# A change to a kernel

A Trainium2 kernel in raw Bass. Each change is traced through the code before it is run; then its result is given, and at the end why.

## The inputs

The reference program's inputs, by name, type and shape:

~~~text
x: float32 [128, 64, 128]
ctx_1024: float32 [128, 64, 128]
mask_1x1xSxS2_if1: int32 [1, 1, 64, 64]
mask_BxS2_if1: int32 [128, 64]
g_xattn: float32 [4]
g_ffn: float32 [4]
L0_xattn_Wq: float32 [128, 128]
L0_xattn_Wk: float32 [128, 128]
L0_xattn_Wv: float32 [128, 128]
L0_xattn_Wp: float32 [128, 128]
L0_xattn_bp: float32 [128]
L0_ffn_ln_gamma: float32 [128]
L0_ffn_ln_beta: float32 [128]
L0_ffn_router_w: float32 [8, 128]
L0_ffn_gate_up_w: float32 [8, 768, 128]
L0_ffn_down_w: float32 [8, 128, 384]
L0_ffn_shared_gate_up_w: float32 [256, 128]
L0_ffn_shared_down_w: float32 [128, 128]
L1_xattn_Wq: float32 [128, 128]
L1_xattn_bq: float32 [128]
L1_xattn_Wk: float32 [128, 128]
L1_xattn_bk: float32 [128]
L1_xattn_Wv: float32 [128, 128]
L1_xattn_bv: float32 [128]
L1_xattn_Wo: float32 [128, 128]
L1_xattn_bo: float32 [128]
L1_ffn_gate_w: float32 [8, 128]
L1_ffn_gate_b: float32 [8]
L1_ffn_rms_w: float32 [8]
L1_ffn_w1: float32 [8, 128, 256]
L1_ffn_b1: float32 [8, 256]
L1_ffn_w2: float32 [8, 256, 128]
L1_ffn_b2: float32 [8, 128]
L2_xattn_w_q: float32 [128, 128]
L2_xattn_w_k: float32 [128, 128]
L2_xattn_w_v: float32 [128, 128]
L2_xattn_w_o: float32 [128, 128]
L2_ffn_weight: float32 [128, 128]
L2_ffn_bias: float32 [128]
L3_xattn_Wq: float32 [16, 128, 8]
L3_xattn_bq: float32 [16, 8]
L3_xattn_Wk: float32 [16, 128, 8]
L3_xattn_bk: float32 [16, 8]
L3_xattn_Wv: float32 [16, 128, 8]
L3_xattn_bv: float32 [16, 8]
L3_xattn_Wo: float32 [128, 128]
L3_xattn_bo: float32 [128]
L3_ffn_router_w: float32 [8, 128]
L3_ffn_w1: float32 [8, 512, 128]
L3_ffn_b1: float32 [8, 512]
L3_ffn_w2: float32 [8, 128, 512]
L3_ffn_b2: float32 [8, 128]
~~~

## The kernel

This version passes the check below. Parts that the changes do not touch are left out, as marked.

~~~python
from contextlib import ExitStack
import numpy as np
import concourse.bass as bass
from concourse import mybir
F32 = mybir.dt.float32
F16 = mybir.dt.float16
BF16 = mybir.dt.bfloat16
F8 = mybir.dt.float8e4
I32 = mybir.dt.int32
ALU = mybir.AluOpType
ACT = mybir.ActivationFunctionType
AX = mybir.AxisListType.X
# ... lines 13 to 15 left out
TOK = BATCH * SEQ
TILES = TOK // P
LT = 4
CW = LT * P
CHUNKS = TILES // LT
NP = CHUNKS + 1
NK = CHUNKS + 2
NS = TILES + 2
NT = TILES + 1
# ... lines 25 to 30 left out
K0 = 4
# ... lines 32 to 38 left out
GT = 8
NG = TILES // GT
# ... lines 41 to 50 left out
def program(nc, a, out):
    xg = nc.dram_tensor("xg", (XROWS, XW), F32, kind="Internal").ap()
    yg = nc.dram_tensor("yg", (YROWS, D), F32, kind="Internal").ap()
    with ExitStack() as ctx:
# ... lines 55 to 62 left out
        x_sb = sb("x_sb", [P, (TILES + LT) * D])
# ... lines 64 to 132 left out
        tokc = sb("tokc", [P, TILES])
# ... lines 134 to 139 left out
        msel = sb("msel", [P, NG, 2, GT, E], BF16)
# ... lines 141 to 144 left out
        mpos = sb("mpos", [P, NG, 2, GT])
        posi = sb("posi", [P, NG, 2, GT], I32)
# ... lines 147 to 174 left out
        s_ps, s_max, s_sub, p_ok, t_ps, pt_ok, pv_ps, rd_ok, at_sb = map(
            sem, ("s_ps", "s_max", "s_sub", "p_ok", "t_ps", "pt_ok", "pv_ps", "rd_ok", "at_sb"))
# ... lines 177 to 199 left out
        CREDITED = [pt_ok, s_sub, t_ps, pv_ps, at_sb, y_ps, x_up, s_ps,
# ... lines 201 to 228 left out
        def _(sp):
# ... lines 230 to 233 left out
            x_tiles = x_sb[:, 0:TILES * D].rearrange("p (t d) -> p t d", d=D)
# ... lines 235 to 325 left out
            def experts(lay):
# ... lines 327 to 332 left out
                if lay == 0:
                    sp.wait_ge(m["sc_done"], 16 * 2 * TILES)
                else:
                    for k in range(4):
                        sp.wait_ge(m[f"sd{k}"], 16 * 2 * GT * (NG // 4))
# ... lines 338 to 370 left out
        def _(pool):
            e = pool
            for s in CREDITED:
                e.sem_inc(s, K0)
# ... lines 375 to 378 left out
            fill(x_sb[:, TILES * D:], 0.0)
# ... lines 380 to 396 left out
            assert n_init[0] == N_INIT
            def ln(ph, i, u):
                n = val(i, u, 1, ph * NP + 1)
                e.wait_ge(ln_mv, n)
                e.tensor_tensor(ve[:, :], mv[:, :, 1], eps[:, :], ALU.add).then_inc(ln_eps, 1)
                e.wait_ge(ln_eps, n)
                e.tensor_tensor(rstd[:, :], ve[:, :], mhalf[:, :], ALU.pow).then_inc(ln_rstd, 1)
            def rope(i, u, k, dst, cos, sin, done, j):
                e.wait_ge(q_ev, val(i, u, 5, j + 2))
                e.tensor_tensor(dst, dst, cos, ALU.mult).then_inc(rope1, 1)
                rot = kv_rot[:, :].rearrange("p (a b) -> p a b", b=cos.shape[-1])
                e.tensor_tensor(rot, rot, sin, ALU.mult).then_inc(rope1, 1)
                e.wait_ge(rope1, val(i, u, 4, 2 * k + 2))
                e.tensor_tensor(dst, dst, rot, ALU.add).then_inc(done, 1)
            def rope_k(i, u):
                rope(i, u, 0, v3(kT[:, :], 8), cosk[:, :].rearrange("p (a b) -> p a b", a=1).broadcast_to([P, 8, SEQ]),
                     sink[:, :].rearrange("p (a b) -> p a b", a=1).broadcast_to([P, 8, SEQ]), kt_ok, 0)
            def rope_v(i, u):
                rot = v3(kv_rot[:, :], 8)
                e.wait_ge(q_ev, val(i, u, 5, 4))
                e.tensor_tensor(v3(v32[:, :], 8), v3(v32[:, :], 8),
                                cosv[:, :].rearrange("p (a b) -> p a b", a=1).broadcast_to([P, 8, SEQ]), ALU.mult).then_inc(rope1, 1)
                e.tensor_tensor(rot, rot, sinv[:, :].rearrange("p (a b) -> p a b", a=1).broadcast_to([P, 8, SEQ]), ALU.mult)\
                    .then_inc(rope1, 1)
                e.wait_ge(rope1, val(i, u, 4, 4))
                if i is not None or u >= 2:
                    e.wait_ge(pv_ps, val(i, u - 1, LT, K0))
                for par in range(2):
                    rows_ = slice(64 * par, 64 * par + 64)
                    m = e.tensor_tensor(v2[rows_, u % 2, :, :].rearrange("p t (x y) -> p (t x) y", y=32)[:, :, DH * par:DH * par + DH],
                                    v3(v32[rows_, :], 64), v3(kv_rot[rows_, :], 64), ALU.add)
                m.then_inc(v_ok, 1)
                e.wait_ge(v_ok, val(i, u, 1, 1))
            def x_bias(lay, i, u):
                if lay == 2:
                    return
                e.wait_ge(ln_xn, val(i, u, 1, ATT[lay] * NP + 1))
                e.tensor_tensor(v3(xs(i, u, 0, LT), LT), v3(xs(i, u, 0, LT), LT),
                                gbo[:, :].rearrange("p (a d) -> p a d", a=1).broadcast_to([P, LT, D]), ALU.add).then_inc(x_b, 1)
            def y_sum(i, u):
                m = MO[0]
                e.wait_ge(m[f"yi{u % 2}"], 16 * (u // 2 + 1) if i is None else i * 16 + 16 * (u // 2 + 1))
                e.tensor_tensor(yin[u % 2][:, :, 0, :], yin[u % 2][:, :, 0, :], yin[u % 2][:, :, 1, :], ALU.add)\
                    .then_inc(m["y2"], 1)
            def attention(lay):
                if lay == 0:
                    rope_k(None, 0)
                if lay == 1:
                    y_sum(None, 0)
                    y_sum(None, 1)
                ln(ATT[lay], None, 0)
                if lay == 0:
                    rope_v(None, 0)
                    rope_k(None, 1)
                ln(ATT[lay], None, 1)
                if lay != 2:
                    e.wait_ge(gb_ok, lay - lay // 3 + 1)
                def turn(i, u):
                    if lay == 0:
                        rope_v(i, u + 1)
                    if lay == 1 and u + 2 < CHUNKS:
                        y_sum(i, u + 2)
                    if i is not None or u + 2 <= CHUNKS:
                        ln(ATT[lay], i, u + 2)
                    x_bias(lay, i, u)
                    if lay == 0:
                        rope_k(i, u + 2)
                turn(None, 0)
                turn(None, 1)
                with e.Fori(0, (CHUNKS - 4) // 2) as i:
                    turn(i, 2)
                    turn(i, 3)
                turn(None, CHUNKS - 2)
                turn(None, CHUNKS - 1)
            def attention_routed(lay):
                m = MO[lay]
                def norm(c):
                    b = (c % 2) * LT
                    e.wait_ge(m["mv"], c + 1)
                    e.tensor_scalar(mrstd[:, 0, b:b + LT], mmv[:, b:b + LT, 1], EPS, None, ALU.add).then_inc(m["ve"], 1)
# ... lines 477 to 505 stand in the diff
                    e.wait_ge(zero_done, 16)
                def norm(g):
                    e.wait_ge(m["mv"], g + 1)
                    if g >= 2:
                        e.wait_ge(m["xn"], g - 1)
                    if lay == 0:
                        e.tensor_scalar(mrstd[:, g % 2, :], mmv[:, :, 1], 1.0 + EPS, EPS * EPS, ALU.mult, ALU.add)\
                            .then_inc(m["ve"], 1)
                    else:
                        e.tensor_scalar(mrstd[:, g % 2, :], mmv[:, :, 1], EPS, None, ALU.add).then_inc(m["ve"], 1)
                    e.wait_ge(m["ve"], g + 1)
                    e.tensor_tensor(mrstd[:, g % 2, :], mrstd[:, g % 2, :],
                                    mhalf[:, 0:1].broadcast_to([P, GT]), ALU.pow).then_inc(m["rstd"], 1)
                def scatter(g):
                    e.wait_ge(m["seq"], MSTEPS[lay] * (g + 1))
                    for c in range(2):
                        for t in range(GT):
                            e.indirect_dma_start(
                                out=xg, out_offset=bass.IndirectOffsetOnAxis(ap=posi[:, g, c, t:t + 1], axis=0),
                                in_=gio[:, g % 2, t, :], in_offset=None, bounds_check=XROWS - 1)\
                                .then_inc(m["sc_done"], 16)
                norm(0)
                for g in range(NG):
                    if g + 1 < NG:
                        norm(g + 1)
                    scatter(g)
            def route1(i, u):
                f = FF[1]
                e.wait_ge(f["r_seq"], val(i, u, RSTEPS[1], 3))
                e.tensor_tensor(rs[:, 1, :], rs[:, 0, :], eps1[:, :], ALU.add).then_inc(f["r_act"], 1)
                e.wait_ge(f["r_act"], val(i, u, 2, 1))
                e.tensor_tensor(rs[:, 2, :], rs[:, 1, :], mhalf[:, :], ALU.pow).then_inc(f["r_act"], 1)
            def feed_forward(lay):
                ln(FFP[lay], None, 0)
                if lay == 1:
                    route1(None, 0)
                with e.Fori(0, CHUNKS // 2) as i:
                    for u in range(2):
                        ln(FFP[lay], i, u + 1)
                        if lay == 1:
                            route1(i, u + 1)
            def results_out(lay):
                m = MO[lay]
                for j in range(NB):
                    e.wait_ge(m["y_ok"], j + 1)
                    b = j % WBUF
                    for t in range(2):
                        e.indirect_dma_start(out=yg, out_offset=bass.IndirectOffsetOnAxis(ap=yidx[:, b, t:t + 1], axis=0),
                                             in_=ysb[:, b, t, :], in_offset=None, bounds_check=YROWS - 1)\
                            .then_inc(m[f"ys{b}"], 16)
                for b in range(WBUF):
                    e.wait_ge(m[f"ys{b}"], 32 * (NB // WBUF))
            attention(0)
            barrier(e, 0)
            dispatch(0)
            barrier(e, 1)
            results_out(0)
            barrier(e, 2)
            attention(1)
            barrier(e, 3)
            feed_forward(1)
            barrier(e, 4)
            attention(2)
            barrier(e, 5)
            feed_forward(2)
            barrier(e, 6)
            attention_routed(3)
            barrier(e, 7)
            results_out(3)
            barrier(e, 8)
            for u in range(CHUNKS):
                y = yfin[u % 4]
                e.wait_ge(MO[3][f"yi{u % 4}"], 16 * (u // 4 + 1))
                e.tensor_tensor(y[:, :, 0, :], y[:, :, 0, :], y[:, :, 1, :], ALU.add).then_inc(MO[3]["y2"], 1)
        @block.scalar
        def _(act):
            e = act
            e.wait_ge(init, N_INIT)
            e.wait_ge(const_in, 16 * N_CONST)
            e.dma_start(xg[E * REGION:, :], a["pads"][E * SLOT:, :]).then_inc(zero_done, 16)
            e.activation(tg[:, :], tg[:, :], ACT.Tanh).then_inc(setup, 1)
            def xt(ph, i, u):
                n = val(i, u, 1, ph * NP + 1)
                e.wait_ge(xt_ps, n)
                if i is not None or u >= 2:
# ... lines 591 to 593 left out
                    else:
                        e.wait_ge(FF[1]["up_ps"], val(i, u - 1, sum(GROUPS[1]), K0))
# ... lines 596 to 601 left out
            def k_out(lay, i, u):
# ... lines 603 to 605 left out
                if i is not None or u >= 2:
                    e.wait_ge(s_ps, val(i, u - 1, LT, K0 + lay * NS))
# ... lines 608 to 613 left out
            def v_out(lay, i, u):
# ... lines 615 to 622 left out
                if i is not None or u >= 2:
                    e.wait_ge(pv_ps, val(i, u - 1, LT, K0 + lay * TILES))
# ... lines 625 to 629 left out
            def q_out(lay, i, u):
                if i is not None or u >= 2:
                    e.wait_ge(s_ps, val(i, u - 1, LT, K0 + lay * NS))
                kw = {} if lay in (0, 2) else {"bias": vec[:, (8 if lay == 1 else 9):(9 if lay == 1 else 10)]}
                q_use(lay, i, u, QUSES[lay] - 1, qT[:, u % 2, :], scale=ATTN_SCALE, **kw)
            def exps(lay, i, u, s):
                e.wait_ge(s_sub, val(i, u, LT, K0 + lay * NS + s + 1))
                e.activation(sc[:, s % 2], sc[:, s % 2], ACT.Exp).then_inc(p_ok, 1)
            def p_high(lay, i, u, s):
                e.wait_ge(t_ps, val(i, u, LT, K0 + lay * NT + s + 1))
                e.wait_ge(pv_ps, val(i, u, LT, K0 + lay * TILES + s - 1))
                e.activation(pT[:, s % 2, :], psT[:, :], ACT.Copy).then_inc(pt_ok, 1)
            def inverse(lay, i, u):
                e.wait_ge(pv_ps, val(i, u, LT, K0 + lay * TILES + LT))
                e.wait_ge(at_sb, val(i, u, 1, K0 + lay * CHUNKS))
# ... lines 645 to 748 left out
            def feed_forward(lay):
# ... lines 750 to 753 left out
                def block_act(i, u, hb):
                    n = u * nb + hb
                    e.wait_ge(f["up_ps"], val(i, u, nb, K0 + hb + 1))
                    e.wait_ge(f["dn_ps"], val(i, u, nb, K0 + hb - 3))
# ... lines 758 to 770 left out
            def dispatch(lay):
# ... lines 772 to 796 left out
                for g in range(NG):
# ... lines 798 to 879 left out
        def _(pe):
# ... lines 881 to 883 left out
            def ln_t(ph, i, u):
                n = val(i, u, 1, ph * NP + 1)
                e.wait_ge(ln_xn, n)
                if ph in ATT and (i is not None or u >= 4):
                    e.wait_ge(x_up, val(i, u - 4, 1, K0 + ATT.index(ph) * CHUNKS + 1))
# ... lines 889 to 916 left out
            def scores(lay, i, u, s):
# ... lines 918 to 921 left out
                e.wait_ge(s_sub, val(i, u, LT, K0 + lay * NS + s))
# ... lines 923 to 940 left out
            def p_turn(lay, i, u, s):
                e.wait_ge(p_ok, val(i, u, LT, lay * NS + s + 1))
                e.wait_ge(pt_ok, val(i, u, LT, lay * NT + s + K0))
# ... lines 944 to 946 left out
            def weigh(lay, i, u, s):
                b = u % 2
                if s == 0:
                    v_ready(e, lay, i, u)
                    e.wait_ge(at_sb, val(i, u, 1, lay * CHUNKS + K0))
                e.wait_ge(pt_ok, val(i, u, LT, lay * NT + s + 1 + K0))
# ... lines 953 to 964 left out
                m.then_inc(pv_ps, 1)
# ... lines 966 to 973 left out
            def out_proj(lay, i, u):
                e.wait_ge(at_sb, val(i, u, 1, lay * CHUNKS + 1 + K0))
                if i is not None or u + 3 <= CHUNKS:
                    e.wait_ge(xt_sb, val(i, u + 3, 1, ATT[lay] * NP + 1))
                elif u >= 1:
                    e.wait_ge(x_up, val(i, u, 1, lay * CHUNKS + K0))
# ... lines 980 to 1017 left out
            def attention_routed(lay):
                m = MO[lay]
                def turn_x(c):
                    e.wait_ge(m["xn"], c + 1)
                    e.wait_ge(x_up, K0 + lay * CHUNKS + c + 2 if c + 2 <= CHUNKS else K0 + (lay + 1) * CHUNKS)
# ... lines 1023 to 1080 left out
                e.wait_ge(m["seq"], MSTEPS[lay] * (NG - 1) + 20)
                e.matmul(psO[:, 0:E], ones16[:, :], macc[:, lay // 3, NG % 2, :], start=True, stop=True).then_inc(m["cnt_ps"], 1)
# ... lines 1083 to 1091 left out
            def dispatch(lay):
# ... lines 1093 to 1136 left out
                for g in range(NG):
# ... lines 1138 to 1145 left out
                    if g + 1 < NG:
                        turn_x(g + 1, 0)
                        turn_x(g + 1, 1)
                e.wait_ge(m["seq"], MSTEPS[lay] * NG)
                e.matmul(psO[:, 0:E], ones16[:, :], macc[:, lay // 3, NG % 2, :], start=True, stop=True).then_inc(m["cnt_ps"], 1)
# ... lines 1151 to 1203 left out
            def feed_forward(lay):
                ph = FFP[lay]
                if lay == 2:
                    e.wait_ge(wq_ok, 8)
                    def quant_out(i, u):
                        e.wait_ge(q16_ok, val(i, u, 1, 1 + K0))
                        e.wait_ge(f16_ok, val(i, u, 1, K0))
# ... lines 1211 to 1221 left out
                def up(i, u, hb):
# ... lines 1223 to 1225 left out
                    e.wait_ge(f["act_ok"], val(i, u, nb, K0 + hb - 3))
                    e.matmul(psU[n % 4], w_ffn[:, hb * P:(hb + 1) * P], xT[:, u % 2, :], start=True, stop=True)\
                        .then_inc(f["up_ps"], 1)
                def down(i, u, hb):
                    n = u * nb + hb
                    y = psG[u % 2]
                    if hb == 0:
                        e.wait_ge(f["g_done"], val(i, u, 1, K0 - 1))
                    e.wait_ge(f["act_ok"], val(i, u, nb, K0 + hb + 1))
# ... lines 1235 to 1276 left out
        def _(dve):
# ... lines 1278 to 1323 left out
            def shift(lay, i, u, s):
                n = val(i, u, LT, lay * NS + s + 1)
                e.wait_ge(s_ps, val(i, u, LT, K0 + lay * NS + s + 1))
                e.wait_ge(t_ps, val(i, u, LT, K0 + lay * NT + s - 1))
# ... lines 1328 to 1331 left out
            def normalise(lay, i, u):
                e.wait_ge(rd_ok, val(i, u, 1, lay * CHUNKS + 1))
                e.wait_ge(y_ps, val(i, u, 1, K0 + lay * CHUNKS))
                e.tensor_tensor(aT[:, :], psO[:, :], rden[:, :], ALU.mult).then_inc(at_sb, 1)
            def x_update(lay, i, u):
                e.wait_ge(y_ps, val(i, u, 1, K0 + lay * CHUNKS + 1))
# ... lines 1338 to 1394 left out
            def attention_routed(lay):
# ... lines 1396 to 1404 left out
                def steps(g, first):
                    k = [MSTEPS[lay] * g + first]
# ... lines 1407 to 1491 left out
                for u in range(CHUNKS + 5):
# ... lines 1493 to 1496 left out
                    for s in range(LT):
# ... lines 1498 to 1520 left out
                        if s == 3:
# ... lines 1522 to 1525 left out
                            if u % 2 == 0 and 0 <= gn < NG:
# ... lines 1527 to 1537 left out
            def dispatch(lay):
# ... lines 1539 to 1645 left out
                for g in range(NG):
                    if g + 1 < NG:
# ... lines 1648 to 1655 left out
                    if g + 1 < NG:
# ... lines 1657 to 1742 left out
            def gating(i, u, part):
                f, total = FF[1], RSTEPS[1]
                k = [{0: 0, 1: 3, 2: 7}[part]]
                first = [True]
                def step(fn, *args):
                    if not first[0]:
                        e.wait_ge(f["r_seq"], val(i, u, total, k[0]))
                    first[0] = False
# ... lines 1751 to 1773 left out
            def feed_forward(lay):
                ph = FFP[lay]
                if lay == 2:
                    def quantise(i, u):
                        if i is not None or u >= 2:
                            e.wait_ge(f_ps, val(i, u - 1, 1, K0))
# ... lines 1780 to 1787 left out
                    with e.Fori(0, CHUNKS // 2) as i:
                        for u in range(2):
                            ln_stats(i, u + 1)
                            e.wait_ge(f_ps, val(i, u, 1, 1 + K0))
                            e.tensor_copy(y16[:, :], psY[:, :]).then_inc(f16_ok, 1)
                            e.wait_ge(f16_ok, val(i, u, 1, 1 + K0))
                            e.tensor_tensor(acc[:, :, :], v3(y16[:, :], LT), bias2[:, :].rearrange("p (a b) -> p a b", a=1)
                                            .broadcast_to([P, LT, D]), ALU.add).then_inc(fb_ok, 1)
                            e.wait_ge(fb_ok, val(i, u, 1, 1 + K0))
# ... lines 1797 to 1802 left out
                def combine1(i, u):
# ... lines 1804 to 1809 left out
                    e.wait_ge(f["dn_ps"], val(i, u, nb, K0 + nb))
                    e.wait_ge(f["g_done"], val(i, u, 1, K0))
# ... lines 1812 to 1847 left out
def kernel(**inputs):
# ... lines 1849 to 1867 left out
    arrays = {
# ... lines 1869 to 1876 left out
        "mask_bk": np.concatenate([arr("mask_BxS2_if1").reshape(TILES, 2, SEQ),
# ... lines 1878 to 1882 left out
        "tokc": 2 * np.arange(TOK, dtype=f32).reshape(TILES, P).T + 1,
# ... lines 1884 to 1928 left out
~~~

## The check

Each version is built for the chip and then run in the instruction-level simulator with its race detector on. The run must end, and the outputs must be finite and agree with the reference within bounds. A version can fail by a data race, a semaphore race, a deadlock, NaN or inf, wrong values, a read of memory that it has not written, or a refusal by the build. The simulator fills memory that was never written with NaN and refuses most reads of bytes that still belong to an earlier tile.

## Change 1, to the kernel above

~~~diff
--- before.py
+++ after.py
@@ -477,29 +477,40 @@
                     e.wait_ge(m["ve"], c + 1)
                     e.tensor_tensor(mrstd[:, 1, b:b + LT], mrstd[:, 0, b:b + LT],
                                     mhalf[:, 0:1].broadcast_to([P, LT]), ALU.pow).then_inc(m["rstd"], 1)
-                def scatter(g, c):
-                    if c == 0:
+                def scatter(k):
+                    g, c, t0 = k // 8, k // 4 % 2, 2 * (k % 4)
+                    if k % 8 == 0:
                         e.wait_ge(m["seq"], MSTEPS[lay] * (g + 1))
-                    for t in range(GT):
+                    for t in range(t0, t0 + 2):
                         e.indirect_dma_start(
                             out=xg, out_offset=bass.IndirectOffsetOnAxis(ap=posi[:, g, c, t:t + 1], axis=0),
                             in_=ring[g % 4][:, t, :], in_offset=None, bounds_check=XROWS - 1)\
                             .then_inc(m[f"sd{g % 4}"], 16)
+                def behind_weighing(u, s):
+                    k = 4 * (u - 6) + s - 3
+                    if k >= 0:
+                        e.wait_ge(pv_ps, K0 + lay * TILES + u * LT + s + 1)
+                        scatter(k)
                 ln(ATT[lay], None, 0)
                 ln(ATT[lay], None, 1)
                 e.wait_ge(gb_ok, lay - lay // 3 + 1)
-                for u in range(CHUNKS + 5):
+                for u in range(CHUNKS):
+                    behind_weighing(u, 0)
                     if u + 2 <= CHUNKS:
                         ln(ATT[lay], None, u + 2)
-                    if 2 <= u < CHUNKS + 2:
+                    if u >= 2:
                         norm(u - 2)
-                    if u < CHUNKS:
-                        x_bias(lay, None, u)
-                    if u >= 6 and u % 2 == 0:
-                        scatter((u - 6) // 2, 0)
-                    if u >= 7 and u % 2 == 1:
-                        scatter((u - 7) // 2, 1)
-                scatter(NG - 1, 1)
+                    x_bias(lay, None, u)
+                    behind_weighing(u, 1)
+                    behind_weighing(u, 2)
+                    behind_weighing(u, 3)
+                first = 4 * (CHUNKS - 6)
+                norm(CHUNKS - 2)
+                for k in range(first, 8 * (NG - 3)):
+                    scatter(k)
+                norm(CHUNKS - 1)
+                for k in range(8 * (NG - 3), 8 * NG):
+                    scatter(k)
             def dispatch(lay):
                 m = MO[lay]
                 if lay == 0:
~~~

### Trace

1. The diff, in order, all on the GpSimd queue inside `attention_routed(lay)`, called with `lay` 3:
 - `scatter(g, c)` becomes `scatter(k)`, with `g, c, t0 = k // 8, k // 4 % 2, 2 * (k % 4)`. It touches `posi`, `ring[g % 4]`, `xg`, the `seq` wait and the `sd{g % 4}` increments.
 - `behind_weighing(u, s)` is new. It waits on `pv_ps` and calls `scatter(4 * (u - 6) + s - 3)`.
 - The loop runs over `range(CHUNKS)` instead of `range(CHUNKS + 5)`, with four `behind_weighing` calls around `ln`, `norm` and `x_bias`.
 - A tail is new: `first`, `norm(CHUNKS - 2)`, scatters `first` to `8 * (NG - 3)`, `norm(CHUNKS - 1)`, then the scatters to `8 * NG`.

2. The sizes. The value of `TILES` is not printed, but `CHUNKS = TILES // 4` and `NG = TILES // 8`, so `CHUNKS = 2 * NG`. The experts' wait uses `NG // 4` for each of four ring slots, which fits NG as a multiple of 4. Numbers below use CHUNKS = 16 and NG = 8 as an example, with formulas beside them.

3. The mapping inside `scatter(k)`. k = 0 gives g 0, c 0, t 0 and 1. k = 3 gives c 0, t 6 and 7. k = 4 gives c 1, t 0 and 1. k = 7 gives c 1, t 6 and 7. k = 8 gives g 1. Eight values of k cover both c and all eight t of one group, 16 DMAs with 16 increments each. Over k from 0 to 8 * NG - 1 each (g, c, t) occurs once, so all rows are sent only if every k is called.

4. The `seq` wait is now made only for `k % 8 == 0`. Do the other k of a group depend on it? They follow it on the same issuing queue, and that wait blocks the issue of everything behind it, so k = 8g + 1 to 8g + 7 are issued later than the wait. `seq` at `MSTEPS[lay] * (g + 1)` covers both c. This closes, as long as k is ascending, which the loops below are.

5. The new wait: `pv_ps >= K0 + lay * TILES + u * LT + s + 1`. The initial credit of K0 comes from `e.sem_inc(s, K0)`, and each `weigh` gives 1. For lay 3, u 6, s 3 the target is 4 + 3 * TILES + 28, the value after the 28th weighing of this layer. The last target, u 15, s 3, is 4 + 3 * TILES + 64, all of the layer's weighings. The totals are reachable.

6. Can the position of that wait block what the weighing needs? `behind_weighing(u, 0)` stands before `ln(ATT[lay], None, u + 2)` from u = 7 on. In `out_proj`, `e.wait_ge(xt_sb, val(i, u + 3, 1, ATT[lay] * NP + 1))` makes the projection of chunk u - 1 need the transposed chunk u + 2, which comes from that very `ln`. If TensorE issues `out_proj(u - 1)` before `weigh(u, 0)`, the GpSimd wait and that wait form a circle at u = 7. If it issues the weighing first, they do not, since `weigh(u, 0)` waits on `at_sb` for chunk u - 1 only. TensorE's turn order in `attention_routed` is in lines left out. The question stays open here.

7. The k values met in the main loop. u = 6: s 0 to 2 give -3 to -1, skipped; s 3 gives 0. u = 7: s 0 to 3 give 1, 2, 3, 4. u = 8: 5, 6, 7, 8. A middle trip, u = 11: 17 to 20. The last, u = 15: 4 * 9 - 3 = 33, then 34, 35, 36. The loop therefore ends with k = 36, in general `4 * (CHUNKS - 7)`.

8. Position of the group starts: k = 8g falls at s 3 of u = 6 + 2g, after `norm(u - 2)`. Before the change the first scatter of g stood in that same iteration, also after `norm(u - 2)`. The `seq` wait therefore has the same normalisation issued ahead of it, which covers the group's chunks 2g and 2g + 1 with room.

9. The tail. `first = 4 * (CHUNKS - 6)` is 40 for CHUNKS = 16. `range(first, 8 * (NG - 3))` is range(40, 40), since 8 * NG - 24 equals 4 * CHUNKS - 24 for every size: this loop is empty. The last loop runs k = 40 to 63. The k values called are 0 to 36 and 40 to 63. Are 37, 38 and 39 called anywhere else? `behind_weighing` for u = 16 would give 37 to 40, but the loop stops at u = 15. No other call of `scatter` exists in this function. They are never called.

10. What those three are. In general they are 8 * (NG - 4) + 5, + 6 and + 7: g = NG - 4, c = 1, t = 2 to 7. Six indirect DMAs are missing, 96 increments on `sd{(NG - 4) % 4}`, which is `sd0` for NG a multiple of 4.

11. Who waits on `sd0`? In the sync engine's `experts(lay)`, for lay other than 0: `sp.wait_ge(m[f"sd{k}"], 16 * 2 * GT * (NG // 4))`. For the example that is 16 * 16 * 2 = 512. The groups on slot 0 are g 0 (256) and g 4 (256 - 96 = 160), so `sd0` ends at 416. The other slots reach 512. No printed line besides the scatter raises `sd0`, and the passing code met the count exactly with 16 DMAs per group. The wait at 512 never passes.

12. Does ring reuse meet the shortage earlier? Group NG - 4 is the last on slot 0, as g + 4 = NG does not exist, so a reuse wait for it is not needed. The hold then stands at the experts' loads: no expert of layer 3 starts, `results_out(3)` waits on `m["y_ok"]` for ever.

13. The remaining norms: the loop makes `norm(0)` to `norm(CHUNKS - 3)`, and the tail makes the last two, each once and ascending, so `ve` and `rstd` totals agree. `x_bias` runs for each u below CHUNKS, and `ln` up to index CHUNKS, as before. DMA operands are unchanged in kind; partition and free shapes are the same.

14. Forecast. The missing three k values follow from plain arithmetic for every CHUNKS and are certain on every schedule. The result is a completion count 96 short, and a wait that cannot be met, in layer 3. If the circle of step 6 exists, it is the same class and comes earlier. Wrong values from the six unsent rows cannot be reached, since the wait stands before the experts use them. A hang is the forecast.

Verdict before the run: it deadlocks (chance of passing: 3 in 100).

### Result

The version deadlocked.

~~~text
DeadlockException: Deadlock detected!
simulate(): machine quiescent with 19 timeline(s) still parked — deadlock:
  core 0 I-2042: parked on SemWait { wait: SyncWait { sync_type: semaphore, id: 234, ant_name: Some("m_sd0_3"), wait_mode: sem_ge_imm, wait_value: Some(512), wait_reg: None }, receive_overhead_ns: 0 }
  core 0 I-21696: parked on SemWait { wait: SyncWait { sync_type: semaphore, id: 225, ant_name: Some("m_xl0_3"), wait_mode: sem_ge_imm, wait_value: Some(16), wait_reg: None }, receive_overhead_ns: 29 }
  core 0 I-28413: parked on SemWait { wait: SyncWait { sync_type: semaphore, id: 225, ant_name: Some("m_xl0_3"), wait_mode: sem_ge_imm, wait_value: Some(16), wait_reg: None }, receive_overhead_ns: 7 }
[cut]
~~~

## Trying a fix

Steps 9 to 11 found this fault. The shown part of the cut message has `m_sd0_3` parked at 512, the count from step 11; both `m_xl0_3` waits for 16 likely follow from it. The tail must start one after the loop's last k, at `4 * (CHUNKS - 6) - 3`.

~~~diff
--- before.py
+++ after.py
@@ -505,5 +505,5 @@
                     behind_weighing(u, 2)
                     behind_weighing(u, 3)
-                first = 4 * (CHUNKS - 6)
+                first = 4 * (CHUNKS - 6) - 3
                 norm(CHUNKS - 2)
                 for k in range(first, 8 * (NG - 3)):
~~~

The loop ends at k = 36 and the tail now runs 37 to 39, then 40 to 63, so every k is called once and `sd0` reaches 512. Group 4's `seq` wait already stands at k = 32, and no new wait is added. The circle of step 6 would be the main remaining risk, but parked waits on experts' semaphores suggest that attention was passed. A race hidden so far is possible; a pass is likely. Chance of passing: 91 in 100.

The patched version passed the check.

The patched version passed; it was not run on a chip. The run confirms that every scatter of the layer is now issued, and that the circle left open in step 6 does not arise in the simulator. The forecast's "suggest that attention was passed" leaned on left-out lines. The patch cures the fault: it adds no wait and gives up no part of the change.

## Why change 1 failed

The rule comes from the code's counts: a wait for at least a count passes only if that many increments are issued, so the k of the loop and of the tail have to join without a gap. Before the change the loop ran over `range(CHUNKS + 5)` and `scatter(NG - 1, 1)` closed it, so each pair of g and c was sent once. A chip would hang too: the Trainium skill's page on debugging hangs names an unsatisfiable semaphore wait as a usual cause.

The trace in hindsight. The forecast was right, by the real cause. Steps 7 and 9 decided it, and step 11 gave the exact wait.

Step 6 is right that the `at_sb` count needs chunk u - 1 only, but it is false if that is read as the only wait: `weigh` with s 0 also has `v_ready(e, lay, i, u)` and a wait on `pt_ok`. That step left the circle open because TensorE's turn order is left out. The patched version keeps the same `pv_ps` waits before the same `ln` calls, so its pass in the simulator settles that no circle exists there.

Step 8 is false as a rule for every g: k = 8g falls in the main loop only up to g = NG - 4, and the last three groups start in the tail, after `norm(CHUNKS - 1)`. Their normalisations are still issued ahead of them, so the forecast stands.

Step 2's example sizes agree with the message's wait value. Step 14 is false in "the six unsent rows": what is missing is six indirect DMAs, and each takes a column `posi[:, g, c, t:t + 1]` of P offsets, so it sends P rows. The forecast does not rest on that.

To carry over. When a change moves work from a loop into a shifted schedule with a separate tail, compute the last index that the loop issues and the first that the tail issues, and compare the total of increments with the consumer's wait.
